# A change to a kernel

A Trainium2 kernel in raw Bass. Each change is traced through the code before it is run; then its result is given, and at the end why.

## The inputs

From the reference program:

~~~python
kernel_name = 'mk_gnn_resnorm_d2_gnn_r32_80f83f'
~~~

The reference program's inputs, by name, type and shape:

~~~text
x: float32 [3125, 16]
src: int32 [100000]
dst: int32 [100000]
edge_attr_8: float32 [100000, 8]
node_vec1: float32 [3125, 1]
L0_gnn_W_msg_tp: float32 [16, 8, 16]
L0_gnn_W_msg_lin: float32 [16, 16]
L0_gnn_W_upd_tp: float32 [16, 16, 16]
L0_gnn_W_upd_lin: float32 [16, 16]
L1_gnn_W1: float32 [64, 32]
L1_gnn_b1: float32 [64]
L1_gnn_W2: float32 [16, 64]
L1_gnn_b2: float32 [16]
~~~

## The kernel

This version passes the check below. Parts that the changes do not touch are left out, as marked.

~~~python
from contextlib import ExitStack
import concourse.bass as bass
from concourse import mybir
ALU = mybir.AluOpType
ACT = mybir.ActivationFunctionType
F32 = mybir.dt.float32
BF16 = mybir.dt.bfloat16
F16 = mybir.dt.float16
I16 = mybir.dt.int16
I32 = mybir.dt.int32
AX = mybir.AxisListType.X
EP = 125
CH = 16
# ... lines 14 to 18 left out
BLOCKS = NA * NB
# ... lines 20 to 31 left out
class Chain:
    def __init__(self, eng, sem, per_step=0):
        self.eng, self.sem, self.per, self.base, self.k = eng, sem, per_step, 0, 0
    def step(self, s):
        assert self.k in (0, self.per)
        self.base, self.k = s * self.per, 0
    def link(self, ins, between=None):
        self.k += 1
        ins.then_inc(self.sem, 1)
        if between is not None:
            between()
        self.eng.wait_ge(self.sem, self.base + self.k)
# ... lines 44 to 66 left out
def live(t, j, tiles):
    return -1 if isinstance(t, int) and not 0 <= t - j < tiles else 0
def early(s, n):
    return isinstance(s, int) and s < n
def gnn_resnorm_kernel(nc, x, src, dst, dst_flat, edge_attr, w_msg_tp, w_msg_lin, w_upd_tp, w_upd_lin,
                       w1_t, b1, w2_t, b2, out):
    N, D = x.shape
# ... lines 74 to 76 left out
    S = E // (EP * CH)
    C = S * CH
    FULLB, TAIL = N // P, N % P
    KM = D * DE
    MW = PARTS * D + 2
# ... lines 82 to 91 left out
    with ExitStack() as ctx:
        def sb(name, shape, dt=F32):
            return ctx.enter_context(nc.sbuf_tensor(name, shape, dt))
        def ps(name, shape):
            return ctx.enter_context(nc.psum_tensor(name, shape, F32))
        def sem(name):
            return ctx.enter_context(nc.semaphore(name))
        table_s = nc.dram_tensor("table_s", (BLOCKS * P, 2 * D), F32, kind="Internal").ap()
        dst16 = nc.dram_tensor("dst16", (E,), I16, kind="Internal").ap()
        table_d = nc.dram_tensor("table_d", (BLOCKS * P, 2 * D), F32, kind="Internal").ap()
        acc = ps("acc", [P, 3, 512])
        tp = ps("tp", [P, 2, 512])
        mm = ps("mm", [P, 2, 512])
        vv = ps("vv", [P, 512])
        iota_n = sb("iota_n", [P, NT], I16)
        iota_p = sb("iota_p", [P, 1], I32)
        part_id = sb("part_id", [P, 1])
        ident = sb("ident", [P, P])
        zeros = sb("zeros", [P, 512], BF16)
        w_msg = sb("w_msg", [P, D])
        w_upd = sb("w_upd", [P, 2, D])
        bd_msg = sb("bd_msg", [P, P])
        bd_upd = sb("bd_upd", [P, P])
        w1 = sb("w1", [P, 2, 2 * HID])
        w2 = sb("w2", [2 * HID, 2 * D])
        bias1 = sb("bias1", [2 * HID, 1])
        bias2 = sb("bias2", [PARTS, CH, 2, D])
# ... lines 119 to 125 stand in the diff
        TEP = TE + 4
        near_or_span = sb("near_or_span", [P, 2 * WIN * TEP], BF16)
        hot_t = near_or_span[:].rearrange("p (k w e) -> p k w e", k=2, w=WIN)
        in_span = [sb("src_in_span", [EP, C, NA, 2], BF16)[:],
                   near_or_span[0:EP, 0:C * NA * 2].rearrange("p (c a t) -> p c a t", a=NA, t=2)]
        xn = sb("xn", [P, BLOCKS, D])
        agg = sb("agg", [P, PADB, D])
        aggl = sb("aggl", [P, PADB, D])
        deg = sb("deg", [P, BLOCKS])
        dis = sb("dis", [P, BLOCKS])
        tmp = sb("tmp", [P, BLOCKS, D])
        tmp2 = sb("tmp2", [P, BLOCKS, D])
        stat = sb("stat", [P, BLOCKS])
        root = sb("root", [P, BLOCKS])
        inv = sb("inv", [P, BLOCKS])
        newton = sb("newton", [P, BLOCKS])
        x1 = sb("x1", [P, BLOCKS, D])
        xz = sb("xz", [P, BLOCKS, 3 * D])
        hot_space = sb("hot_space", [P, 2 * CH * NT], BF16)
        hots = hot_space[0:EP, :].rearrange("p (k c n) -> p k c n", k=2, c=CH)
        space32 = hot_space[:].bitcast(F32)
        nouter = space32[:, 0:BLOCKS * D * D].rearrange("p (b i h) -> p b i h", b=BLOCKS, i=D)
        turned = space32[:, BLOCKS * D * D:BLOCKS * D * D + 1024].rearrange("p (t n) -> p t n", t=2)
        sums = space32[:, BLOCKS * D * D + 1024:BLOCKS * D * D + 1024 + 1536].rearrange("p (t n) -> p t n", t=3)
        fidx = space32[0:EP, 0:C]
        span = space32[0:EP, C:2 * C]
        dst_int = space32[0:EP, 2 * C:3 * C].bitcast(I32)
        dst_short = sb("dst_short", [EP, C], I16)
# ... lines 154 to 157 left out
        passed = space32[0:1, 3 * C:3 * C + S * (BLOCKS - 1)].rearrange("p (s b) -> p s b", s=S)
        base = sb("base", [1, S])
        near_row = sb("near_row", [1, S])
        base_i = sb("base_i", [1, S], I32)
        near = sb("near", [1, 1])
        near_i = sb("near_i", [1, 1], I32)
# ... lines 164 to 185 left out
        t1 = small_space[:, 4 * CH * D:6 * CH * D].rearrange("p (c t d) -> p c t d", c=CH, t=2)
# ... lines 187 to 191 left out
        rest = aggl[0:EP].rearrange("p (c w) d -> p c w d", c=CH)
        part_space = sb("part_space", [EP, max(2 * 2 * CH * YW, CH * MW)], BF16)
        parts = part_space[:, 0:CH * MW].rearrange("p (c m) -> p c m", m=MW)
# ... lines 195 to 205 left out
        sq = agg[0:EP].rearrange("p (c w) d -> p c w d", c=CH)
# ... lines 207 to 209 left out
        idx_in = sem("idx_in")
# ... lines 211 to 221 left out
        tab_made = sem("tab_made")
# ... lines 223 to 248 left out
        idx2_placed = sem("idx2_placed")
# ... lines 250 to 254 left out
        msg_pe = sem("msg_pe")
        msg_made = sem("msg_made")
        part_made = sem("part_made")
        split_chain = sem("split_chain")
        prod_made = sem("prod_made")
        hot_made = sem("hot_made")
        dhot_made = sem("dhot_made")
        hot_used = sem("hot_used")
        prod_used = sem("prod_used")
        acc_zero = sem("acc_zero")
        acc_done = sem("acc_done")
        sums_out = sem("sums_out")
        node_pe = sem("node_pe")
        node_act = sem("node_act")
        node_dve = sem("node_dve")
        node_chain = sem("node_chain")
        table_ready = sem("table_ready")
        table_out = sem("table_out")
        rows2_in = [sem("rows2_in0"), sem("rows2_in1")]
        xt_pe = sem("xt_pe")
        xt_out = sem("xt_out")
        h_pe = sem("h_pe")
        h_out = sem("h_out")
# ... lines 278 to 283 stand in the diff
        hot2_made = sem("hot2_made")
        hot2_used = sem("hot2_used")
        prod2_used = sem("prod2_used")
        acc2_zero = sem("acc2_zero")
        acc2_done = sem("acc2_done")
        sums2_out = sem("sums2_out")
        out_ready = sem("out_ready")
        out_stored = sem("out_stored")
        x_lo = x[0:FULLB * P, :].rearrange("(h p) d -> p h d", p=P)
        out_lo = out[0:FULLB * P, :].rearrange("(h p) d -> p h d", p=P)
        N_WEIGHT_DMAS = 2 + 2 * 8 + 3 * 2 + 3 * 2
# ... lines 295 to 301 stand in the diff
                sp.dma_start(attr[:, k].rearrange("p c j -> p (c j)"),
                             edge_attr[bass.ds(s, 1)].rearrange("o p f -> (o p) f")).then_inc(attr_in[k], 16)
            load_attr(0, 0)
            load_attr(1, 1)
            sp.wait_ge(consts_ready, 1)
            sp.dma_start(xn[:, 0:FULLB, :], x_lo).then_inc(nodes_in, 16)
            sp.dma_start(xn[0:TAIL, FULLB, :], x[FULLB * P:N, :]).then_inc(nodes_in, 16)
            sp.dma_start(w_msg[:], w_msg_tp.rearrange("i j h -> (i j) h")).then_inc(weights_in, 16)
            sp.dma_start(w_upd[:], w_upd_tp.rearrange("(t i) h k -> (i h) t k", t=2)).then_inc(weights_in, 16)
            for g in range(8):
                r = slice(g * D, (g + 1) * D)
                sp.dma_start(bd_msg[r, r], w_msg_lin).then_inc(weights_in, 16)
                sp.dma_start(bd_upd[r, r], w_upd_lin).then_inc(weights_in, 16)
            for j in range(2):
                r = 2 * RW * j + D
                sp.dma_start(w1[r:r + 2 * D, j, 0:HID], w1_t).then_inc(weights_in, 16)
                sp.dma_start(w1[r:r + D, j, HID:2 * HID], w1_t[D:2 * D, :]).then_inc(weights_in, 16)
                sp.dma_start(w1[r + D:r + 2 * D, j, HID:2 * HID], w1_t[0:D, :]).then_inc(weights_in, 16)
            for g in range(2):
                sp.dma_start(w2[g * HID:(g + 1) * HID, g * D:(g + 1) * D], w2_t).then_inc(weights_in, 16)
                sp.dma_start(bias1[g * HID:(g + 1) * HID, :], b1.unsqueeze(1)).then_inc(weights_in, 16)
                sp.dma_start(bias2[:, :, g, :], bcast(b2.unsqueeze(0).unsqueeze(0), (PARTS, CH, D))).then_inc(weights_in, 16)
            sp.wait_ge(dst16_made, 1)
            sp.dma_start(dst16.rearrange("(p k) -> p k", p=EP), dst_short[:]).then_inc(dst16_out, 16)
            sp.wait_ge(dst16_out, 16)
            def load_dst(s, k, landed_in):
                sp.dma_start(dst_all[:, k, :],
                             bcast(dst16.rearrange("(s e) -> s e", s=S)[bass.ds(s, 1), :], (P, TE))).then_inc(landed_in[k], 16)
# ... lines 330 to 360 left out
            sp.wait_ge(out_stored, 32)
        @block.gpsimd
        def _(pool):
            nc.gpsimd.iota(iota_n[:], [[1, NT]], base=0, channel_multiplier=0).then_inc(iota_made, 1)
            nc.gpsimd.iota(iota_p[:], [[0, 1]], base=0, channel_multiplier=1).then_inc(iota_made, 1)
            nc.gpsimd.iota(block_start[:], [[P, BLOCKS - 1]], base=P, channel_multiplier=0).then_inc(iota_made, 1)
            pool.wait_ge(idx_in, 48)
            def hold(signal, count):
                pool.wait_ge(signal, count)
                pool.sem_inc(pool_held, 1)
            def gather(rows, table, which, k, c, signal):
                nc.gpsimd.indirect_dma_start(
                    rows, None, table, bass.IndirectOffsetOnAxis(ap=idx_now[:, k, which, c:c + 1], axis=0)
                ).then_inc(signal, 16)
            def place_indices(which, s, k, copied, count):
                nc.gpsimd.tensor_copy(idx_now[:, k, which, :],
                                      idx[which][:, bass.ds(s * CH, CH)]).then_inc(copied, 1)
                hold(copied, count)
            def first_rows(s, k):
                if not early(s, 2):
                    hold(outer_made, s - 1)
                place_indices(1, s, k, idx_placed, s + 1)
                for c in range(CH):
# ... lines 384 to 399 stand in the diff
            is_near = pool.value_load(near_i[0:1, 0:1], min_val=0, max_val=1)
            with pool.If(is_near == 1):
                pool.wait_ge(table_out, 16)
                for s in range(LEAD):
                    source_rows(s, s % 4)
                with pool.Fori(LEAD, S - STEPS + 1, STEPS) as i:
                    for u in range(STEPS):
                        source_rows(i + u, (LEAD + u) % 4)
            with pool.Else():
                first_rows(0, 0)
                first_rows(1, 1)
                with pool.Fori(2, S - 1, 2) as i:
                    first_rows(i, 0)
                    first_rows(i + 1, 1)
                pool.wait_ge(table_out, 32)
                second_rows(0, 0)
                second_rows(1, 1)
                with pool.Fori(2, S - 1, 2) as i:
                    second_rows(i, 0)
                    second_rows(i + 1, 1)
        @block.tensor
        def _(pe):
            T = nc.tensor
            def clear_acc(done):
                for bank in range(3):
                    ins = T.matmul(acc[:, bank, :], zeros[:, 0:P], zeros[:], start=True, stop=False,
                                   skip_group_check=True)
                ins.then_inc(done, 1)
# ... lines 428 to 437 left out
            def turn(s, k, q):
                if q == 0:
                    pe.wait_ge(outer_made, s + 1)
                if not (early(s, 1) and q < 2):
# ... lines 442 to 446 left out
            def messages(s, k, q, slot):
                pe.wait_ge(turned_out, s * Q + q + 1)
                if q == 0 and not early(s, 1 + slot):
                    pe.wait_ge(msg_made, s - slot)
                for j in range(QC):
                    c = q * QC + j
                    ins = T.matmul(mm[0:EP, k * slot, c * D:(c + 1) * D], outer_t[:, q % 2, j * EP:(j + 1) * EP],
                                   w_msg[:], start=True, stop=True)
                ins.then_inc(msg_pe, 1)
            def pick(s, k, half, bank, onehots, tables, out_sem, done):
# ... lines 457 to 459 left out
                if not early(s, 1):
# ... lines 461 to 467 left out
            def pick_sum(s, k, half):
                if half == 0:
                    pe.wait_ge(hot_t2_made, WIN * (s + 1))
                    pe.wait_ge(win_tab2_made, s + 1)
                    if not early(s, 1):
# ... lines 473 to 482 left out
            def add_sources(s, k, chunks, onehot, products, made, onehots, done):
# ... lines 484 to 493 left out
                if chunks.stop == CH and done is not None:
# ... lines 495 to 527 left out
            def layer_rows(s, slot, q, banks, arrived):
                if q == 0:
                    arrived()
                if not (early(s, 1) and q < banks):
                    pe.wait_ge(xt_out, s * Q + q - (banks - 1))
                for j in range(2):
                    c = q * QC + 2 * j
                    ins = T.transpose(tp[:, q % banks, j * EP:(j + 1) * EP],
                                      gath[:, slot, c:c + 2].rearrange("p c f d -> p (c f d)"), ident[0:EP, 0:EP])
                ins.then_inc(xt_pe, 1)
            def hidden(s, q, banks):
                pe.wait_ge(xt_out, s * Q + q + 1)
                if not (early(s, 1) and q < banks):
# ... lines 541 to 546 left out
            def vectors(s, q):
                pe.wait_ge(h_out, s * Q + q + 1)
                if q == 0:
                    if not early(s, 1):
# ... lines 551 to 558 left out
            def near_second(t, r):
# ... lines 560 to 575 left out
                def add(first, last):
# ... lines 577 to 580 left out
                    if first == 0 and not early(s4, 1):
# ... lines 582 to 617 left out
            def back(s, k):
                pe.wait_ge(prod_made, s + 1)
                for c in range(CH):
# ... lines 621 to 626 left out
                    for b in range(NB):
                        ins = T.matmul(acc[:, 2, GW + b * NA:GW + (b + 1) * NA],
                                       dhot[:, c % 4, b * P:(b + 1) * P],
                                       in_span[1][:, bass.ds(s * CH + c, 1), :, 0].rearrange("p o a -> p (o a)"),
# ... lines 631 to 723 left out
        def _(act):
            A = nc.scalar
            def copy_turned(s, q):
                act.wait_ge(turned_pe, s * Q + q + 1)
                if not (early(s, 1) and q < 2):
                    act.wait_ge(msg_pe, s * Q + q - 1)
                A.activation(outer_t[:, q % 2, 0:QC * EP], tp[:, q % 2, 0:QC * EP], ACT.Copy).then_inc(turned_out, 1)
            def out_messages(s, k, slot):
                act.wait_ge(msg_pe, s * Q + Q)
                if not early(s, 2):
                    act.wait_ge(part_made, s - 1)
                A.activation(msg[:, k].rearrange("p c t d -> p (c t d)")[:, 0:CH * D],
                             mm[0:EP, k * slot, 0:CH * D], ACT.Silu,
                             scale=float(KM) ** -0.5).then_inc(msg_made, 1)
            def place_window(s, k, width, picked_by, count, made):
                if not early(s, 2):
                    act.wait_ge(picked_by, count)
                first = act.value_load(base_i[0:1, bass.ds(s, 1)], min_val=0, max_val=BLOCKS - 1)
                A.activation(win_tab[:, k, :, 0:width],
                             rows_tab[:].rearrange("p b t r -> p b (t r)")[:, bass.ds(first, WIN), 0:width],
                             ACT.Copy).then_inc(made, 1)
            def near_first(t, r):
                if 0 <= live(t, 0, S):
                    place_window(t, r % 2, PARTS * D, picked_pe, 2 * (t - 1), win_tab_made)
                for q in range(Q):
                    if 0 <= live(t, 2, S):
                        copy_turned(t - 2, q)
                    if 0 <= live(t, 0, S) and q in (1, 2):
                        half = q - 1
                        act.wait_ge(picked_pe, 2 * t + half + 1)
                        if half == 0 and not early(t, 1):
# ... lines 755 to 760 left out
                if 0 <= live(t, 0, S):
                    act.wait_ge(hot_t_made, WIN * (t + 1))
                    for w in range(WIN):
                        if not (early(t, 1) and w == 0):
                            act.wait_ge(counted, WIN * t + w)
                        A.activation(count_junk, hot_t[:, r % 2, w, 0:TE], ACT.Copy,
                                     accum_out=counts[:, bass.ds(t, 1), w]).then_inc(counted, 1)
            def copy_rows(s, q, banks):
                act.wait_ge(xt_pe, s * Q + q + 1)
                if not (early(s, 1) and q < 2):
                    act.wait_ge(h_pe, s * Q + q - 1)
                A.activation(x_t[:, q % 2, :], tp[:, q % banks, 0:2 * EP], ACT.Copy).then_inc(xt_out, 1)
            def relu(s, q, banks):
                act.wait_ge(h_pe, s * Q + q + 1)
                if not (early(s, 1) and q < 2):
                    act.wait_ge(v_pe, s * Q + q - 1)
                A.activation(h[:, q % 2, 0:QC * EP], mm[:, q % banks, 0:QC * EP], ACT.Relu,
                             bias=bias1[:, 0:1]).then_inc(h_out, 1)
            def copy_vectors(s, k):
                act.wait_ge(v_pe, (s + 1) * Q)
                if not early(s, 2):
                    act.wait_ge(msg2_made, s - 1)
                A.activation(v[:, k].rearrange("p c t d -> p (c t d)"), vv[0:EP, :], ACT.Copy).then_inc(v_out, 1)
                A.activation(vsq[:, k].rearrange("p c t d -> p (c t d)"), vv[0:EP, :], ACT.Square).then_inc(v_out, 1)
            def near_second(t, r):
                if 0 <= live(t, 0, S):
                    place_window(t, r % 2, PARTS * RW, picked2_pe, t - 1, win_tab2_made)
                if 0 <= live(t, 2, S):
                    for q in range(Q):
                        copy_rows(t - 2, q, 1)
                        relu(t - 2, q, 1)
                    copy_vectors(t - 2, (r - 2) % 2)
# ... lines 793 to 799 stand in the diff
                    act.wait_ge(scattered2, t - 4 + 1)
                    if not early(t - 4, 1):
                        act.wait_ge(wsum_added, t - 4)
                    A.activation(wtile[:], mm[:, 1, 0:WIN * YW], ACT.Copy, scale=1.0 / Z_SCALE).then_inc(wtile_out, 1)
            def front2(s, k):
                copy_rows(s, 0, 2)
                copy_rows(s, 1, 2)
                relu(s, 0, 2)
                copy_rows(s, 2, 2)
                relu(s, 1, 2)
                copy_rows(s, 3, 2)
                relu(s, 2, 2)
                relu(s, 3, 2)
                copy_vectors(s, k)
            def out_messages_two(s, k):
                for q in range(Q):
                    copy_turned(s, q)
                out_messages(s, k, 1)
            def none(s, k):
                pass
            def copy_sums(done, out_sem, scale=1.0):
                act.wait_ge(done, 1)
                for bank in range(3):
# ... lines 823 to 845 left out
            with act.If(is_near == 1):
                act.wait_ge(tab_made, 1)
# ... lines 848 to 852 left out
                act.wait_ge(tab_made, 2)
                run_steps(act, S, near_second, 4)
                copy_sums(acc2_done, sums2_out, 1.0 / Z_SCALE)
            with act.Else():
                run_tiles(act, S, out_messages_two, none)
                copy_sums(acc_done, sums_out)
                node_update()
                run_tiles(act, S, front2, none)
                copy_sums(acc2_done, sums2_out, 1.0 / Z_SCALE)
            act.wait_ge(root_asked, 2)
            give_root(stat)
        @block.vector
        def _(dve):
            V = nc.vector
            ch = Chain(dve, setup)
            link = ch.link
            V.memset(zeros[:], 0.0)
            V.memset(xn[:], 0.0)
            V.memset(agg[:], 0.0)
            V.memset(aggl[:], 0.0)
            V.memset(bd_msg[:], 0.0)
            V.memset(bd_upd[:], 0.0)
            V.memset(w1[:], 0.0)
# ... lines 876 to 881 stand in the diff
            link(V.tensor_copy(part_id[:], iota_p[:]))
            link(V.tensor_scalar(ident[:], iota_n[:, 0:P], part_id[:, 0:1], None, ALU.is_equal))
            V.tensor_scalar(part_id[:], part_id[:], 1.0, None, ALU.mult).then_inc(consts_ready, 1)
            dve.wait_ge(consts_ready, 1)
# ... lines 886 to 892 stand in the diff
                                                op0=ALU.is_ge, op1=ALU.add))
                link(V.scalar_tensor_tensor(out=within[which][:], in0=span, scalar=-float(NT), in1=fidx,
                                            op0=ALU.mult, op1=ALU.add))
                for twice in range(2):
                    ins = V.tensor_tensor(in_span[which][:, :, :, twice],
                                          bcast(iota_n[0:EP, 0:NA].unsqueeze(1), (EP, C, NA)),
                                          bcast(span.unsqueeze(2), (EP, C, NA)), ALU.is_equal)
                link(ins)
            link(V.tensor_copy(fidx, idx[1][:]))
            tiles_of = fidx.rearrange("p (s c) -> p s c", c=CH)
            link(V.tensor_reduce(ends[:, 0, :], tiles_of, AX, ALU.min))
            link(V.tensor_reduce(ends[:, 1, :], tiles_of, AX, ALU.max))
            V.tensor_scalar(ends[:, 1, :], ends[:, 1, :], -1.0, None, ALU.mult).then_inc(ends_dve, 1)
            dve.wait_ge(ends_pe, 1)
            V.tensor_reduce(end_col[:], tp[0:2 * S, 0, 0:EP], AX, ALU.min).then_inc(ends_dve, 1)
            dve.wait_ge(ends_pe, 2)
            link(V.tensor_copy(end_row[:].rearrange("p t s -> p (t s)"), tp[0:1, 1, 0:2 * S]))
            link(V.tensor_tensor(passed, bcast(end_row[:, 0, :].unsqueeze(2), (1, S, BLOCKS - 1)),
                                 bcast(block_start[:].unsqueeze(1), (1, S, BLOCKS - 1)), ALU.is_ge))
            link(V.tensor_reduce(base[:], passed, AX, ALU.add))
            link(V.tensor_copy(base_i[:], base[:]))
            link(V.scalar_tensor_tensor(out=near_row[:], in0=base[:], scalar=float(P), in1=end_row[:, 1, :],
                                        op0=ALU.mult, op1=ALU.add))
            link(V.tensor_scalar(near_row[:], near_row[:], -float(WIN * P), None, ALU.is_gt))
            link(V.tensor_reduce(near[:], near_row[:], AX, ALU.min))
            for w in range(WIN):
                ins = V.tensor_scalar(base_row[:, :, w], base[:], float(w), None, ALU.add)
            ins.then_inc(ends_dve, 1)
            dve.wait_ge(ends_dve, 3)
            V.tensor_copy(near_i[:], near[:]).then_inc(near_known, 1)
            dve.wait_ge(ends_pe, 3)
            link(V.tensor_scalar(window[:].rearrange("p s w -> p (s w)"), mm[:, 0, 0:S * WIN], float(P), None,
                                 ALU.mult))
            for twice in range(2):
                ins = V.tensor_tensor(within_win[:, :, twice].rearrange("p (s c) -> p s c", c=CH), tiles_of,
                                      bcast(window[0:EP, :, 0].unsqueeze(2), (EP, S, CH)), ALU.subtract)
            link(ins)
            link(V.tensor_scalar(window[:].rearrange("p s w -> p (s w)"), window[:].rearrange("p s w -> p (s w)"),
                                 part_id[:, 0:1], None, ALU.add))
# ... lines 932 to 939 stand in the diff
                schain.step(s)
                dve.wait_ge(msg_made, s + 1)
                m = msg[:, k].rearrange("p c t d -> p (c t d)")[:, 0:CH * D].rearrange("p (c d) -> p c d", c=CH)
                rst = rest.rearrange("p c t d -> p (c t d)")[:, 0:CH * D].rearrange("p (c d) -> p c d", c=CH)
                if not early(s, 1):
                    dve.wait_ge(prod_made, s)
# ... lines 946 to 953 stand in the diff
            def spread(target, which, s, source, width):
                full = (EP, CH, NA, width // 2, 2)
                return V.tensor_tensor(
                    target.rearrange("p c a (m t) -> p c a m t", t=2),
                    bcast(source.rearrange("p c (m t) -> p c m t", t=2).unsqueeze(2), full),
                    bcast(in_span[which][:, bass.ds(s * CH, CH), :, :].unsqueeze(3), full), ALU.mult)
            def make_outer(s, k):
                if not early(s, 2):
                    dve.wait_ge(turned_pe, (s - 1) * Q)
                V.tensor_tensor(outer[:, k], bcast(xj[:, k].unsqueeze(3), (EP, CH, D, DE)),
                                bcast(attr[:, k].unsqueeze(2), (EP, CH, D, DE)), ALU.mult).then_inc(outer_made, 1)
            def turned_onehots(s, k, arrived, picked, count, made):
                dve.wait_ge(arrived[k], landed(s, k, 1))
                if not early(s, 2):
                    dve.wait_ge(picked, count)
                    if made is hot_t_made:
                        dve.wait_ge(counted, WIN * (s - 1))
                for w in range(WIN):
                    V.tensor_scalar(hot_t[:, k, w, 0:TE], dst_all[:, k, :], window[:, bass.ds(s, 1), w], None,
                                    ALU.is_equal).then_inc(made, 1)
            class onehots_between:
                def __init__(self, s, k, onehot):
# ... lines 976 to 979 left out
                def emit(self):
                    self.c += 1
                    return V.tensor_scalar(self.onehot[:, self.k, self.c - 1, :], iota_n[0:EP, :],
                                           within[0][:, bass.ds(self.s * CH + self.c - 1, 1)], None, ALU.is_equal)
                def rest(self, made):
# ... lines 985 to 987 left out
            xchain = Chain(dve, xj_chain, 1)
            def near_first(t, r):
                if 0 <= live(t, 0, S):
                    turned_onehots(t, r % 2, dst_in, picked_pe, 2 * (t - 1), hot_t_made)
                if 0 <= live(t, 1, S):
                    s, k = t - 1, (r - 1) % 2
                    xchain.step(s)
                    dve.wait_ge(attr_in[k], landed(s, k, 1))
                    dve.wait_ge(picked_out, 2 * (s + 1))
                    rows = picked.rearrange("p (c t d) -> p c t d", c=CH, t=PARTS)
                    if not early(s, 2):
                        dve.wait_ge(outer_made, s - 1)
                    xchain.link(V.tensor_tensor(xj[:, k], rows[:, :, 0, :], rows[:, :, 1, :], ALU.add))
                    V.tensor_tensor(xj[:, k], xj[:, k], rows[:, :, 2, :], ALU.add).then_inc(xj_made, 1)
                    dve.wait_ge(xj_made, s + 1)
                    make_outer(s, k)
                if 0 <= live(t, 3, S):
                    s, k = t - 3, (r - 3) % 2
                    if not early(s, 2):
                        dve.wait_ge(scattered, s - 1)
                    more = onehots_between(s, k, hots)
                    split_messages(s, k, more)
# ... lines 1010 to 1016 stand in the diff
                    hchain.link(ins, more)
                z = gath[:, slot][:, :, 0:4:3, :]
                m = msg[:, k]
                vk = v[:, k]
                lk(V.tensor_reduce(rnorm[:], vsq[:, k], AX, ALU.add))
                lk(V.tensor_scalar(rnorm[:], rnorm[:], UNIT_FLOOR ** 2, 0.5, ALU.max, ALU.mult))
                lk(V.reciprocal(rnorm[:], rnorm[:]))
                lk(V.tensor_tensor(sq, vk, z, ALU.mult))
# ... lines 1025 to 1031 stand in the diff
                lk(V.tensor_reduce(scal[:], sq, AX, ALU.add))
                lk(V.tensor_tensor(scal[:], scal[:], rnorm[:], ALU.mult))
                lk(V.tensor_tensor(sq, vk, bcast(scal[:].unsqueeze(3), full), ALU.mult))
                for w in range(2):
                    ins = V.tensor_tensor(m[:, :, w, :], t1[:, :, 1 - w, :], sq[:, :, w, :], ALU.subtract)
                ins.then_inc(msg2_made, 1)
                if more is not None:
                    more()
                dve.wait_ge(msg2_made, s + 1)
            def split_both(s, k, more):
                wchain.step(s)
                def lk(ins):
                    wchain.link(ins, more)
                m = msg[:, k]
# ... lines 1046 to 1053 stand in the diff
                if 0 <= live(t, 5, S):
                    s = t - 5
                    dve.wait_ge(wtile_out, s + 1)
                    first = dve.value_load(base_i[0:1, bass.ds(s, 1)], min_val=0, max_val=BLOCKS - 1)
                    there = wsum[:, bass.ds(first, WIN), :]
                    V.tensor_tensor(there, there, wtile[:].rearrange("p (w m) -> p w m", w=WIN),
                                    ALU.add).then_inc(wsum_added, 1)
                if 0 <= live(t, 3, S):
                    s, k, slot = t - 3, (r - 3) % 2, (r - 3) % 4
                    if not early(s, 2):
                        dve.wait_ge(scattered2, s - 1)
                    V.tensor_tensor(win_hot[:, k].rearrange("p c (n t) -> p c n t", t=2),
                                    bcast(iota_n[0:EP, 0:WIN * P].rearrange("p (n t) -> p n t", t=2).unsqueeze(1),
                                          (EP, CH, WIN * P // 2, 2)),
                                    bcast(within_win[:, bass.ds(s * CH, CH), :].unsqueeze(2), (EP, CH, WIN * P // 2, 2)),
                                    ALU.is_equal)
                    dve.wait_ge(near_rows[slot], landed(s, slot, CH, 4))
                    dve.wait_ge(picked2_out, s + 1)
                    dve.wait_ge(v_out, 2 * (s + 1))
                    more = onehots_between(s, k, hots2)
                    reflect(s, k, slot, more)
                    split_both(s, k, more)
                    spread(prod2[:, k], 0, s, parts2[:, k, 0], YW).then_inc(prod2_made, 1)
                    more.rest(hots2_made)
# ... lines 1078 to 1081 left out
            def back(s, k):
                split_messages(s, k)
                if not early(s, 2):
                    dve.wait_ge(hot_used, (s - 1) * CH)
                spread(prod[:, k], 0, s, parts, MW).then_inc(prod_made, 1)
                for c in range(CH):
                    if not (early(s, 1) and c < 4):
                        dve.wait_ge(hot_used, s * CH + c - 3)
                    V.tensor_scalar(dhot[:, c % 4, :], iota_n[0:EP, :], within[1][:, bass.ds(s * CH + c, 1)], None,
                                    ALU.is_equal)
                    V.tensor_scalar(hot[:, c % 4, :], iota_n[0:EP, :], within[0][:, bass.ds(s * CH + c, 1)], None,
# ... lines 1093 to 1095 left out
            def back2(s, k):
# ... lines 1097 to 1100 left out
                for w in range(2):
                    if not early(s, 1):
                        dve.wait_ge(hot2_used, (2 * s + w - 1) * CH)
                    spread(prod2[:, w], w, s, parts2[:, k, w], YW).then_inc(prod2_made, 1)
                    for c in range(CH):
                        if not (early(s, 1) and w == 0 and c < 4):
                            dve.wait_ge(hot2_used, (2 * s + w) * CH + c - 3)
                        V.tensor_scalar(hot2[:, c % 4, :], iota_n[0:EP, :], within[w][:, bass.ds(s * CH + c, 1)], None,
                                        ALU.is_equal).then_inc(hot2_made, 1)
            def sum_parts(target, width, parts_in):
                for b in range(NB):
# ... lines 1112 to 1114 left out
                    nl(V.tensor_tensor(at, cols[:, :, 0:D], cols[:, :, D:2 * D], ALU.add))
                    for i in range(2, parts_in):
                        nl(V.tensor_tensor(at, at, cols[:, :, i * D:(i + 1) * D], ALU.add))
            def inverse_root(value, target, turn):
                dve.wait_ge(root_given, turn)
                nl(V.reciprocal(target, root[:]))
                nl(V.tensor_tensor(newton[:], target, target, ALU.mult))
                nl(V.tensor_tensor(newton[:], newton[:], value, ALU.mult))
                nl(V.tensor_scalar(newton[:], newton[:], -0.5, 1.5, ALU.mult, ALU.add))
                nl(V.tensor_tensor(target, target, newton[:], ALU.mult))
            b3 = (P, BLOCKS, D)
            def layernorm(values, scratch, target, turn):
                nl(V.tensor_reduce(stat[:], values[:], AX, ALU.add))
                nl(V.tensor_scalar(stat[:], stat[:], 1.0 / D, None, ALU.mult))
                nl(V.tensor_tensor(values[:], values[:], bcast(stat[:].unsqueeze(2), b3), ALU.subtract))
                nl(V.tensor_tensor(scratch[:], values[:], values[:], ALU.mult))
                nl(V.tensor_reduce(stat[:], scratch[:], AX, ALU.add))
                V.tensor_scalar(stat[:], stat[:], 1.0 / D, NORM_EPS, ALU.mult, ALU.add).then_inc(root_asked, 1)
                dve.wait_ge(root_asked, turn - 1)
                inverse_root(stat[:], inv[:], turn)
                nl(V.tensor_tensor(target, values[:], bcast(inv[:].unsqueeze(2), b3), ALU.mult))
            def make_table(source, col):
                tab = rows_tab[:, 0:BLOCKS]
# ... lines 1138 to 1145 stand in the diff
                    nl(V.tensor_copy(bias2_parts[:], bias2[:]))
                    nl(V.tensor_scalar(past_row[:], part_id[0:PARTS, :], float(i), -1.0, ALU.is_ge, ALU.mult))
                    nl(V.scalar_tensor_tensor(out=bias2[:], in0=bias2_parts[:], scalar=past_row[:, 0:1], in1=bias2[:],
                                              op0=ALU.mult, op1=ALU.add))
                nl(V.tensor_copy(bias2_parts[:], bias2[:]))
                dve.wait_ge(sums_out, 3)
                sum_parts(agg, MW, PARTS)
                for b in range(NB):
                    cols = sums[:, b // 2, (b % 2) * GW:(b % 2 + 1) * GW].rearrange("p (a m) -> p a m", a=NA)
                    nl(V.tensor_tensor(deg[:, b:BLOCKS:NB].unsqueeze(2), cols[:, :, PARTS * D:PARTS * D + 1],
                                       in_degree(b), ALU.add))
                V.tensor_scalar(deg[:], deg[:], DEG_FLOOR, None, ALU.max).then_inc(node_dve, 1)
                dve.wait_ge(node_dve, 1)
                inverse_root(deg[:], dis[:], 1)
                dve.wait_ge(node_pe, 2)
                nl(V.tensor_scalar(aggl[:].rearrange("p b d -> p (b d)"), mm[:, 0, :], float(D) ** -0.5, None,
                                   ALU.mult))
                V.tensor_tensor(nouter, bcast(xn[:].unsqueeze(3), (P, BLOCKS, D, D)),
                                bcast(aggl[:, 0:BLOCKS, :].unsqueeze(2), (P, BLOCKS, D, D)),
                                ALU.mult).then_inc(node_dve, 1)
                dve.wait_ge(node_act, 2 + UPD)
                V.tensor_copy(stat[:], deg[:]).then_inc(node_dve, 1)
                dve.wait_ge(node_pe, 4 + 2 * UPD)
                nl(V.tensor_scalar(tmp[:].rearrange("p b d -> p (b d)"), mm[:, 0, 0:BLOCKS * D], float(D) ** -0.5,
                                   None, ALU.mult))
                nl(V.scalar_tensor_tensor(out=tmp[:], in0=xn[:], scalar=2.0, in1=tmp[:], op0=ALU.mult, op1=ALU.add))
                layernorm(tmp, tmp2, x1[:], 2)
                nl(V.tensor_copy(xz[:, :, D:2 * D], x1[:]))
                nl(V.scalar_tensor_tensor(out=xz[:, :, 0:D], in0=x1[:], scalar=Z_SCALE,
                                          in1=bcast(dis[:].unsqueeze(2), b3), op0=ALU.mult, op1=ALU.mult))
                V.tensor_copy(xz[:, :, 2 * D:3 * D], xz[:, :, 0:D]).then_inc(table_ready, 1)
            def finish(extra):
                dve.wait_ge(sums2_out, 3)
                sum_parts(tmp2, YW, PARTS2)
                if extra:
                    for i in range(PARTS2):
                        nl(V.tensor_tensor(tmp2[:], tmp2[:], wsum[:, 0:BLOCKS, i * D:(i + 1) * D], ALU.add))
                nl(V.tensor_tensor(tmp2[:], tmp2[:], bcast(dis[:].unsqueeze(2), b3), ALU.mult))
                nl(V.tensor_tensor(tmp2[:], tmp2[:], x1[:], ALU.add))
                nl(V.tensor_scalar(tmp2[:], tmp2[:], 0.0, None, ALU.max))
                nl(V.tensor_tensor(tmp[:], tmp2[:], x1[:], ALU.add))
                layernorm(tmp, tmp2, tmp[:], 3)
                V.tensor_copy(stat[:], deg[:]).then_inc(out_ready, 1)
            is_near = dve.value_load(near_i[0:1, 0:1], min_val=0, max_val=1)
            dve.wait_ge(nodes_in, 32)
            with dve.If(is_near == 1):
                V.memset(hot_t[:, :, :, TE:TEP], 0.0)
                tab = rows_tab[:].rearrange("p b t r -> p b (t r)")[:, 0:BLOCKS]
# ... lines 1194 to 1201 stand in the diff
                dve.wait_ge(cnt_out, 2)
                dve.wait_ge(cnt_pe, 2)
                node_update(lambda b: tp[:, 1, b:BLOCKS:NB].unsqueeze(2))
                make_table(x1[:], 0)
                make_table(xz[:, :, 0:D], D)
                V.tensor_copy(stat[:], deg[:]).then_inc(tab_made, 1)
                run_steps(dve, S, near_second, 5)
                finish(True)
            with dve.Else():
                nch.k = 0
                place(1)
                run_tiles(dve, S, front, back)
                node_update(lambda b: sums[:, 2, GW + b * NA:GW + (b + 1) * NA].unsqueeze(2))
                run_tiles(dve, S, nothing, back2)
                finish(False)
_INS = [("x", "x"), ("src", "src"), ("dst", "dst"), ("dst", "dst_flat"), ("edge_attr_8", "edge_attr"),
        ("L0_gnn_W_msg_tp", "w_msg_tp"), ("L0_gnn_W_msg_lin", "w_msg_lin"),
        ("L0_gnn_W_upd_tp", "w_upd_tp"), ("L0_gnn_W_upd_lin", "w_upd_lin"),
        ("L1_gnn_W1", "w1_t"), ("L1_gnn_b1", "b1"), ("L1_gnn_W2", "w2_t"), ("L1_gnn_b2", "b2")]
def kernel(**inputs):
    import numpy as np
    import concourse.bacc as bacc
    from concourse.bass_utils import run_bass_kernel_spmd
    nc = bacc.Bacc("TRN2", target_bir_lowering=False, num_devices=1)
    arrays, args = {}, []
    for given, name in _INS:
# ... lines 1228 to 1230 left out
        elif name in ("src", "dst"):
# ... lines 1232 to 1242 left out
~~~

## The check

Each version is built for the chip and then run in the instruction-level simulator with its race detector on. The run must end, and the outputs must be finite and agree with the reference within bounds. A version can fail by a data race, a semaphore race, a deadlock, NaN or inf, wrong values, a read of memory that it has not written, or a refusal by the build. The simulator fills memory that was never written with NaN and refuses most reads of bytes that still belong to an earlier tile.

## Change 1, to the kernel above

~~~diff
--- before.py
+++ after.py
@@ -119,7 +119,7 @@
         bias2_parts = sb("bias2_parts", [PARTS, CH, 2, D], BF16)
         ones_parts = sb("ones_parts", [PARTS, P], BF16)
         past_row = sb("past_row", [PARTS, 1])
-        idx = [sb("src_idx", [EP, C], I32), sb("dst_idx", [EP, C], I32)]
+        idx = [sb("src_idx", [EP, C + CH], I32), sb("dst_idx", [EP, C], I32)]
         idx_now = sb("idx_now", [EP, 4, 2, CH], I32)
         within = [sb("src_within", [EP, C]), sb("dst_within", [EP, C])]
         within_win = within[1][:].bitcast(I16).rearrange("p (c t) -> p c t", t=2)
@@ -278,6 +278,7 @@
         v_pe = sem("v_pe")
         v_out = sem("v_out")
         msg2_made = sem("msg2_made")
+        rows_read = sem("rows_read")
         house_chain = sem("house_chain")
         split2_chain = sem("split2_chain")
         prod2_made = sem("prod2_made")
@@ -295,7 +296,7 @@
         block = ctx.enter_context(nc.Block())
         @block.sync
         def _(sp):
-            sp.dma_start(idx[0][:], src).then_inc(idx_in, 16)
+            sp.dma_start(idx[0][:, 0:C], src).then_inc(idx_in, 16)
             sp.dma_start(idx[1][:], dst).then_inc(idx_in, 16)
             sp.dma_start(dst_int, dst_flat.rearrange("(p k) -> p k", p=EP)).then_inc(idx_in, 16)
             def load_attr(s, k):
@@ -384,16 +385,17 @@
                     gather(xj[:, k, c, :], x, 1, k, c, rows_in[k])
             def second_rows(s, k):
                 if not early(s, 2):
-                    hold(msg2_made, s - 1)
+                    hold(rows_read, s - 1)
                 place_indices(0, s, k, idx2_placed, s * 2 + 1)
                 place_indices(1, s, k, idx2_placed, s * 2 + 2)
                 for c in range(CH):
                     gather(gath[:, k, c, 0:2, :].rearrange("p a d -> p (a d)"), table_s, 0, k, c, rows2_in[k])
                     gather(gath[:, k, c, 2:4, :].rearrange("p a d -> p (a d)"), table_d, 1, k, c, rows2_in[k])
             def source_rows(s, r):
-                if not early(s, 4):
-                    hold(msg2_made, s - 3)
-                place_indices(0, s, r, idx2_placed, s + 1)
+                if early(s, 4):
+                    place_indices(0, s, r, idx2_placed, s + 1)
+                else:
+                    hold(idx2_placed, s + 1)
                 for c in range(CH):
                     gather(gath[:, r, c, 0:2, :].rearrange("p a d -> p (a d)"), table_s, 0, r, c, near_rows[r])
             pool.wait_ge(near_known, 1)
@@ -793,7 +795,7 @@
                 if 0 <= live(t, 0, S):
                     act.wait_ge(picked2_pe, t + 1)
                     if not early(t, 4):
-                        act.wait_ge(msg2_made, t - 3)
+                        act.wait_ge(rows_read, t - 3)
                     A.activation(gath[:, r % 4, :, 2:4, :], tp[0:EP, 1, 0:CH * RW].rearrange("p (c f d) -> p c f d", c=CH, f=2),
                                  ACT.Copy).then_inc(picked2_out, 1)
                 if 0 <= live(t, 4, S):
@@ -876,6 +878,7 @@
             V.memset(w2[:], 0.0)
             V.memset(ones_row[:], 1.0)
             V.memset(ones_parts[:], 1.0)
+            V.memset(idx[0][:, C:C + CH], 0)
             V.memset(rows_tab[:], 0.0)
             link(V.memset(parts, 1.0))
             dve.wait_ge(iota_made, 3)
@@ -886,7 +889,7 @@
             dve.wait_ge(idx_in, 48)
             V.tensor_copy(dst_short[:], dst_int).then_inc(dst16_made, 1)
             def place(which):
-                link(V.tensor_copy(fidx, idx[which][:]))
+                link(V.tensor_copy(fidx, idx[which][:, 0:C]))
                 link(V.tensor_scalar(span, fidx, float(NT), None, ALU.is_ge))
                 for a in range(2, NA):
                     link(V.scalar_tensor_tensor(out=span, in0=fidx, scalar=float(NT * a), in1=span,
@@ -932,8 +935,8 @@
             link(V.tensor_copy(base_col[:], mm[0:S * WIN, 1, 0:1]))
             link(V.tensor_scalar(select[:], iota_n[0:S * WIN, 0:BLOCKS], base_col[:, 0:1], None, ALU.is_equal))
             place(0)
-            schain = Chain(dve, split_chain, 4)
-            wchain = Chain(dve, split2_chain, 3)
+            schain = Chain(dve, split_chain, 3)
+            wchain = Chain(dve, split2_chain, 2)
             nch = Chain(dve, node_chain)
             nl = nch.link
             def split_messages(s, k, more=None):
@@ -946,8 +949,7 @@
                 schain.link(V.tensor_copy(parts[:, :, 0:D], m), more)
                 schain.link(V.tensor_tensor(rst, m, parts[:, :, 0:D], ALU.subtract), more)
                 schain.link(V.tensor_copy(parts[:, :, D:2 * D], rst), more)
-                schain.link(V.tensor_tensor(rst, rst, parts[:, :, D:2 * D], ALU.subtract), more)
-                V.tensor_copy(parts[:, :, 2 * D:3 * D], rst).then_inc(part_made, 1)
+                V.tensor_tensor(parts[:, :, 2 * D:3 * D], rst, parts[:, :, D:2 * D], ALU.subtract).then_inc(part_made, 1)
                 if more is not None:
                     more()
                 dve.wait_ge(part_made, s + 1)
@@ -1010,7 +1012,7 @@
                     spread(prod[:, k], 0, s, parts, MW).then_inc(prod_made, 1)
                     more.rest(hots_made)
             full = (EP, CH, 2, D)
-            hchain = Chain(dve, house_chain, 12)
+            hchain = Chain(dve, house_chain, 11)
             def reflect(s, k, slot, more):
                 hchain.step(s)
                 def lk(ins):
@@ -1025,7 +1027,12 @@
                 lk(V.tensor_reduce(scal[:], sq, AX, ALU.add))
                 lk(V.tensor_tensor(scal[:], scal[:], rnorm[:], ALU.mult))
                 lk(V.tensor_tensor(sq, vk, bcast(scal[:].unsqueeze(3), full), ALU.mult))
-                lk(V.tensor_tensor(t1, z, sq, ALU.subtract))
+                V.tensor_tensor(t1, z, sq, ALU.subtract).then_inc(rows_read, 1)
+                if more is not None:
+                    more()
+                dve.wait_ge(rows_read, s + 1)
+                if more is not None and not (isinstance(s, int) and s + 4 >= S):
+                    V.tensor_copy(idx_now[:, slot, 0, :], idx[0][:, bass.ds((s + 4) * CH, CH)]).then_inc(idx2_placed, 1)
                 for w in range(2):
                     ins = V.tensor_tensor(sq[:, :, w, :], vk[:, :, w, :], t1[:, :, 1 - w, :], ALU.mult)
                 lk(ins)
@@ -1046,8 +1053,7 @@
                 def part(i):
                     return parts2[:, k, :, :, i * D:(i + 1) * D].rearrange("p w c d -> p c w d")
                 lk(V.tensor_copy(part(0), m))
-                lk(V.tensor_tensor(rest, m, part(0), ALU.subtract))
-                lk(V.tensor_copy(part(1), rest))
+                lk(V.tensor_tensor(part(1), m, part(0), ALU.subtract))
             def near_second(t, r):
                 if 0 <= live(t, 0, S):
                     turned_onehots(t, r % 2, dst2_in, picked2_pe, t - 1, hot_t2_made)
@@ -1138,8 +1144,7 @@
                 nl(V.tensor_copy(tab[:, :, 0, col:col + D], source))
                 nl(V.tensor_tensor(tmp2[:], source, tab[:, :, 0, col:col + D], ALU.subtract))
                 nl(V.tensor_copy(tab[:, :, 1, col:col + D], tmp2[:]))
-                nl(V.tensor_tensor(tmp2[:], tmp2[:], tab[:, :, 1, col:col + D], ALU.subtract))
-                nl(V.tensor_copy(tab[:, :, 2, col:col + D], tmp2[:]))
+                nl(V.tensor_tensor(tab[:, :, 2, col:col + D], tmp2[:], tab[:, :, 1, col:col + D], ALU.subtract))
             def node_update(in_degree):
                 dve.wait_ge(weights_in, 16 * N_WEIGHT_DMAS)
                 for i in range(1, PARTS):
@@ -1194,8 +1199,7 @@
                 nl(V.tensor_copy(tab[:, :, 0:D], xn[:]))
                 nl(V.tensor_tensor(tmp2[:], xn[:], tab[:, :, 0:D], ALU.subtract))
                 nl(V.tensor_copy(tab[:, :, D:2 * D], tmp2[:]))
-                nl(V.tensor_tensor(tmp2[:], tmp2[:], tab[:, :, D:2 * D], ALU.subtract))
-                V.tensor_copy(tab[:, :, 2 * D:3 * D], tmp2[:]).then_inc(tab_made, 1)
+                V.tensor_tensor(tab[:, :, 2 * D:3 * D], tmp2[:], tab[:, :, D:2 * D], ALU.subtract).then_inc(tab_made, 1)
                 run_steps(dve, S, near_first, 3)
                 dve.wait_ge(counted, WIN * S)
                 V.memset(wsum[:], 0.0).then_inc(cnt_out, 1)
~~~

### Trace

1. The hunks in order.
- `src_idx` grows to `[EP, C + CH]`, 64 bytes per partition.
- A new semaphore `rows_read` is added.
- The source index load narrows to `idx[0][:, 0:C]`.
- `second_rows` holds on `rows_read`. `source_rows` places indices itself only for static s < 4, otherwise it holds on `idx2_placed`.
- ACT's write of `gath[..., 2:4, :]` waits on `rows_read`.
- DVE memsets the pad columns `C:C + CH`.
- `place` slices `0:C`.
- `schain` goes 4 to 3, `wchain` 3 to 2, `hchain` 12 to 11.
- `split_messages`, `split_both`, `make_table` and the first table build subtract straight into the narrow destination.
- `reflect` signals `rows_read` after `t1` and, in the near path, copies the indices of tile s + 4 into `idx_now` with an increment of `idx2_placed`.

2. Pad bytes. Does the memset collide with the load? The DMA writes columns 0 to C-1 and the memset writes C to C+15, so the bytes are disjoint. Later reads of the pad are on DVE, behind many linked waits on DVE's own chain. The memset has an I32 tile and value 0, and `place` reads exactly C columns into `fidx`, so shapes agree.

3. Chain counts. `split_messages` has three remaining `schain.link` calls: copy, subtract, copy; the last instruction carries `part_made`. That is 3. `split_both` links copy and subtract: 2. In `reflect` the links are reduce, scalar, reciprocal, `sq`, then (after the two lines at 1025) reduce, `scal`, `sq`, which with the printed order makes the head. Counting the calls: `vsq` reduce 1, floor 2, reciprocal 3, `sq = vk*z` 4, reduce 5, `scal*rnorm` 6, `sq` 7, `lk(ins)` after the pair 8, reduce 9, `scal` 10, `sq` 11. The constant 11 holds, and the old 12 included `t1`.

4. `more` calls. `reflect` still calls it 13 times (11 links, `rows_read`, `msg2_made`), and `split_both` twice, 15 against CH = 16. `more.rest(hots2_made)` follows; its body is left out, but it existed to emit what remains, and `split_messages` already called `more` fewer than 16 times.

5. Narrow subtracts. Is the value altered? The Trainium skill says the Vector engine computes in fp32 internally, so rounding on write gives what a copy of the fp32 difference gave. `rest` is no longer needed by `split_both`. Operands are SBUF. In the first table build `tab_made` now rides on the subtract itself, still the third write. This closes.

6. `rows_read` as the release of `gath`. DVE reads `z` in `sq = vk*z` and in `t1 = z - sq`; afterwards `reflect` does not read `z`. The increment is on the `t1` instruction, and its linked predecessors have completed. PE's transposes of the same slot are upstream through `v_out`, on which DVE waits (`2 * (s + 1)`). For ACT at t = 4, `act.wait_ge(rows_read, 1)` means tile 0 is read. For `second_rows(2, 0)`, `hold(rows_read, 1)` means slot 0 is free. Both close.

7. `idx_now` overwrite. DVE at tile s writes `idx_now[:, slot, 0, :]` for tile s + 4. The gathers of tile s read that slot; `near_rows[slot]` has been waited for at `landed(s, slot, CH, 4)` before `reflect`, so those gathers have landed. No data clash here.

8. Steady counts on `idx2_placed`. Pool contributes 4 for s = 0..3. DVE tile 0 makes 5, and pool's tile 4 asks for `s + 1 = 5`. DVE tile 10 makes 15, and pool's tile 14 asks 15. Statically peeled last tiles skip when `s + 4 >= S`; a register s one past gives index S, which the 16 pad columns cover. Loop limits are left out, so the last register s is not checked further. No deadlock shows: tile s + 4 asks only for DVE tile s.

9. Two writers of `idx2_placed`. Can pool's early waits be met by DVE's increment? Pool runs, for s = 1, 2, 3,
`place_indices(0, s, r, idx2_placed, s + 1)`, that is a `tensor_copy` incrementing by 1 and then `hold(copied, count)` with counts 2, 3, 4, then gathers that read the copied indices. The wait stands for that copy's completion; on GpSimd it is needed, because the Trainium skill states that consecutive Pool instructions are not a barrier between the cores.
DVE's first increment comes in `near_second` at t = 3, tile 0. Its waits are `near_rows[0]` (tile 0's gathers), `picked2_out >= 1`, `v_out >= 2`, and `rows_read >= 1`, plus `dst2_in` and one-hot waits of its own.

10. Looking for an edge from pool's copies 1 to 3 to that increment. `v_out` for tile 0 comes from ACT at t = 2, `copy_rows(0, ...)`, `relu`, `copy_vectors`, each behind PE's work on tile 0. `picked2_out` comes from one-hots and `win_tab2`, which pool does not feed in printed lines. Printed DVE waits name `near_rows[slot]` with slot 0 only. `near_rows[1]`, `[2]` and `[3]` belong to tiles 1 to 3 and are consumed for DVE tiles 1 to 3, later. PE's near body is partly left out, so an edge there is not visible. Nothing printed orders DVE's +1 after pool's second, third or fourth copy.

11. Concretely: pool has completed copies 0, 1 and 2 (value 3) and issued copy 3, waiting for 4. If DVE's tile-0 increment lands first, the value is 4 and the hold passes with copy 3 unfinished. Gathers for tile 3 would then read `idx_now[:, 3, 0, :]` with no order after its write. Typical timing puts pool far ahead, since tile 0 must cross PE, ACT and DVE, but that is timing, not order. Before the change only pool raised this semaphore, so each count named one copy.

12. The far branch. `second_rows` raises `idx2_placed` from pool alone, and `back2`, whose lines are left out, presumably gives no `more`, so the DVE copy stays out. The fault needs the near branch, which the tables and windows are built to serve; the drawn inputs are not printed.

13. Weighing. Memory, chain counts, operands and slot release hold. The remaining fault is one semaphore raised by two engines without order while pool waits for 2, 3 and 4 on it. A race detector that follows order rather than timing should report it on `idx2_placed` before any wrong value appears. The forecast is a semaphore race, with a pass possible if a left-out edge orders the two or the far branch runs.

Verdict before the run: it fails with a semaphore race (chance of passing: 30 in 100).

### Result

The version failed with a semaphore race.

~~~text
SemaphoreRace: DVE (I-12390) increments semaphore 144:idx2_placed from 4 to 5 and is not ordered after Pool (I-282)'s wait for it >= 2, which can be met by Pool (I-280) (incremented it to 2) and also by this update: on hardware the wait may pass after either.
~~~

## Trying a fix

Steps 9 to 11 found this fault: Pool's tile-1 copy I-280 raises `idx2_placed` to 2 for wait I-282, while DVE I-12390, the copy in `reflect`, raises it from 4 to 5. That copy needs its own semaphore, which counts `s - 3` at Pool's tile `s`.

~~~diff
--- before.py
+++ after.py
@@ -280,4 +280,5 @@
         msg2_made = sem("msg2_made")
         rows_read = sem("rows_read")
+        idx_ahead = sem("idx_ahead")
         house_chain = sem("house_chain")
         split2_chain = sem("split2_chain")
@@ -396,5 +397,5 @@
                     place_indices(0, s, r, idx2_placed, s + 1)
                 else:
-                    hold(idx2_placed, s + 1)
+                    hold(idx_ahead, s - 3)
                 for c in range(CH):
                     gather(gath[:, r, c, 0:2, :].rearrange("p a d -> p (a d)"), table_s, 0, r, c, near_rows[r])
@@ -1033,5 +1034,5 @@
                 dve.wait_ge(rows_read, s + 1)
                 if more is not None and not (isinstance(s, int) and s + 4 >= S):
-                    V.tensor_copy(idx_now[:, slot, 0, :], idx[0][:, bass.ds((s + 4) * CH, CH)]).then_inc(idx2_placed, 1)
+                    V.tensor_copy(idx_now[:, slot, 0, :], idx[0][:, bass.ds((s + 4) * CH, CH)]).then_inc(idx_ahead, 1)
                 for w in range(2):
                     ins = V.tensor_tensor(sq[:, :, w, :], vk[:, :, w, :], t1[:, :, 1 - w, :], ALU.mult)
~~~

In the near branch `idx2_placed` is now raised by Pool alone, counts 1 to 4, and `idx_ahead` by DVE alone. DVE tile 0 gives 1, which Pool's tile 4 awaits; tile 14 awaits 11, given by DVE tile 10. The new semaphore takes no tensor space. Left are the left-out loop limits, any left-out reader of `pool_held`, which now rises once less per steady tile, and a data race that the first message may have hidden. Chance of passing: 83 in 100.

The patched version passed the check.

The run confirms that two counts, one per engine, remove the race, and that no second fault stood behind it in the simulator; the patched version was not run on a chip. It cures the fault: each wait now names one engine's copy. It keeps the early placing by DVE and gives up no overlap. The forecast lists `pool_held`, "which now rises once less per steady tile", among what is left; change 1 did that, and the patch leaves it alone.

## Why change 1 failed

A wait for at least a count can be met by any increment. Where all increments are 1, as here, one that the wait did not count is safe only when it is ordered after the wait, or after the increments that the wait counted. The first half of that rule is in the message.

DVE's first increment had neither order towards Pool's waits for 2, 3 and 4. Before the change Pool alone raised `idx2_placed`, and each copy was followed by its own `hold` before the next one.

On a chip the value rule is the same, and the wait may pass after either increment. The order needed is improbable in time, and harm is not shown; not run.

The trace in hindsight. The forecast before the first run was right. Steps 9 to 11 decided it. The message names the wait for 2; step 11 worked the wait for 4, the same fault two counts later.

Step 4's account of `more.rest` and step 12's `back2` ("presumably gives no `more`") rested on left-out lines. Step 10 left PE's hidden waits open; the failure settles that they give no such order. Step 8's doubt about the last register s was not settled by the failure; the pass of the patched version, which keeps those lines, showed no fault there.

To carry over. When a change lets a second engine increment, by the same amount, a semaphore that another engine already counts and waits on, check for each wait on it whether every increment that the wait does not count is ordered after the wait, or after the increments that it counts; if neither, the wait may pass before the work it stands for is done.
